# A change to a kernel

A Trainium2 kernel in raw Bass. Each change is traced through the code before it is run; then its result is given, and at the end why.

## The inputs

From the reference program:

~~~python
kernel_name = 'mk_adaln_attn_ffn_d1_seqx_r4_40f01f'
~~~

The reference program's inputs, by name, type and shape:

~~~text
x: float32 [2, 1024, 256]
fside_16xSxS_0: float32 [16, 1024, 1024]
cond_64: float32 [2, 64]
mask_BxS_bk0: bool [2, 1024]
L0_cond_g_in: float32 [256]
L0_cond_null_attn_bias: float32 [16]
L0_cond_Wq: float32 [256, 1024]
L0_cond_Wkv: float32 [256, 128]
L0_cond_Wo: float32 [1024, 256]
L0_cond_g_out: float32 [256]
L0_attn_Wq: float32 [32, 256]
L0_attn_bq: float32 [32]
L0_attn_Wk: float32 [32, 256]
L0_attn_bk: float32 [32]
L0_attn_Wv: float32 [256, 256]
L0_attn_bv: float32 [256]
L0_attn_gamma: float32 [1]
L0_cond2_wt: float32 [8, 256]
L0_cond2_wg: float32 [8, 64]
L0_cond2_w_gate: float32 [8, 256, 128]
L0_cond2_w_up: float32 [8, 256, 128]
L0_cond2_w_down: float32 [8, 128, 256]
L0_cond2_sw_gate: float32 [256, 256]
L0_cond2_sw_up: float32 [256, 256]
L0_cond2_sw_down: float32 [256, 256]
L0_ffn_w_router: float32 [256]
L0_ffn_w_block: float32 [256, 256]
~~~

## The kernel

This version passes the check below. Parts that the changes do not touch are left out, as marked.

~~~python
from contextlib import ExitStack
import concourse.bass as bass
from concourse import mybir
F32 = mybir.dt.float32
BF16 = mybir.dt.bfloat16
U8 = mybir.dt.uint8
ALU = mybir.AluOpType
ACT = mybir.ActivationFunctionType
AX_X = mybir.AxisListType.X
P = 128
B, N, D = 2, 1024, 256
TB = N // P
NT = B * TB
KD = D // P
CH = 512
NC_ = B * N // CH
H1, DH = 16, 64
NP1 = H1 // 2
H2, DQ, DV = 8, 4, 32
# ... lines 20 to 31 left out
I32 = mybir.dt.int32
# ... lines 33 to 77 left out
def program(nc, x, bias1, cond, mask, g_in, null_bias, wq1, wkv1, wo1, g_out, wq2T, bq2, wk2T, bk2, wv2T,
            bv2, gamma, wtT, wgT, w_gate, w_up, w_down, sw_gate, sw_up, sw_down, w_router, w_block, out):
    top = ExitStack()
    with top:
# ... lines 82 to 85 left out
        def tensor(stack, name, shape, dt=F32):
            return stack.enter_context(nc.sbuf_tensor(once(name), shape, dt))
        def psum(stack, name, shape, dt=F32):
            return stack.enter_context(nc.psum_tensor(once(name), shape, dt))
        sems = [0]
        def sem(stack, name):
            sems[0] += 1
            return stack.enter_context(nc.semaphore(name))
# ... lines 94 to 160 left out
        early_keys = tensor(top, "early_keys", [1, 1], mybir.dt.int32)
# ... lines 162 to 167 left out
        def mix_all():
            with ExitStack() as s2:
                V2 = tensor(s2, "V2", [P, NT, H2 * DV])
                OB = tensor(s2, "OB", [P, NT, H2 * DV])
                parts_dram = [nc.dram_tensor(f"parts_{n}", (3, H2 * DQ, B * N), BF16).ap() for n in "qk"]
                with ExitStack() as st:
                    W2 = [tensor(st, f"W2{n}", [P, KD, H2 * DQ]) for n in "qk"]
                    b2 = [tensor(st, f"b2{n}", [H2 * DQ, 1]) for n in "qk"]
                    Wv = tensor(st, "Wv", [P, KD, D])
                    bv_b = tensor(st, "bv_b", [P, D])
                    QF = [tensor(st, f"QF{n}", [H2 * DQ, B * N]) for n in "qk"]
                    RF = tensor(st, "RF", [H2 * DQ, B * N])
                    PA = [tensor(st, f"PA{n}", [H2 * DQ, 3, B * N], BF16) for n in "qk"]
# ... lines 181 to 188 left out
                    s_parts = [sem(st, f"s_parts{n}") for n in "qk"]
# ... lines 190 to 195 left out
                    def _(sp):
# ... lines 197 to 200 left out
                        sp.dma_start(bv_b[:, :], bv2.rearrange("(a n) -> a n", a=1).broadcast_to([P, D])).then_inc(s_w, 16)
# ... lines 202 to 206 left out
                    def _(pe):
# ... lines 208 to 218 left out
                        for n in range(2):
                            for c in range(NC_):
# ... lines 221 to 223 left out
                                for k in range(KD):
                                    mm = pe.matmul(psQ[m % 2][0:H2 * DQ, :], W2[n][:, k, :], FT[:, k, c * CH:(c + 1) * CH],
# ... lines 226 to 242 left out
                    def _(dve):
                        chain, after, count = own_results(dve, s_dve)
                        dve.wait_ge(s_w, 96)
                        for n in range(2):
                            for c in range(NC_):
                                dve.wait_ge(s_q, n * NC_ + c + 1)
                                dve.tensor_scalar(QF[n][:, c * CH:(c + 1) * CH], psQ[(n * NC_ + c) % 2][0:H2 * DQ, :],
                                                  b2[n][:, 0:1], float(DQ) ** -0.5 if n == 0 else 1.0,
# ... lines 251 to 261 left out
                        for t in range(NT):
                            dve.wait_ge(s_v, t + 1)
                            dve.tensor_tensor(V2[:, t, :], psV[t % 2][:, 0:D], bv_b[:, :], ALU.add).then_inc(s_vc, 1)
                with ExitStack() as st:
# ... lines 266 to 269 left out
                    KS = DQ * 6
# ... lines 271 to 311 left out
                    def _(sp):
                        def load(i):
                            for b in range(B):
                                wait(sp, s_done, (i - 1) * NU + (b + 1) * TB)
                                row = 0
                                for n, first in PAIRS:
                                    sp.dma_start(QA[b][row:row + n * DQ, :],
                                                 parts_dram[0][0:n, bass.ds(i * DQ, DQ), b * N:(b + 1) * N]
                                                 ).then_inc(qk_loaded[b], 16)
                                    for c in range(n):
                                        sp.dma_start(KA[b][row + c * DQ:row + (c + 1) * DQ, :],
                                                     parts_dram[1][first, bass.ds(i * DQ, DQ), b * N:(b + 1) * N]
                                                     ).then_inc(qk_loaded[b], 16)
                                    row += n * DQ
# ... lines 326 to 453 left out
                with ExitStack() as st:
                    gam = tensor(st, "gam", [P, 1])
# ... lines 456 to 459 left out
                    def _(sp):
                        sp.dma_start(gam[:, :], gamma.rearrange("(a n) -> a n", a=1).broadcast_to([P, 1])).then_inc(s_g, 16)
                    @blk.vector
                    def _(dve):
                        dve.wait_ge(s_g, 16)
                        for c in range(4):
                            s = slice(4 * c, 4 * c + 4)
                            dve.scalar_tensor_tensor(out=A[:, s, :], in0=OB[:, s, :], scalar=gam[:, 0:1], in1=A[:, s, :],
# ... lines 468 to 472 left out
        def mix_few():
# ... lines 474 to 479 left out
            with ExitStack() as st:
# ... lines 481 to 565 left out
                def _(pe):
# ... lines 567 to 576 left out
                    def project(n, hh):
                        for k in range(KD):
                            mm = pe.matmul(projected(n, hh)[:, :], W2x[n][:, k, hh, :], FT2[:, k, :],
# ... lines 580 to 584 left out
                    for n in range(2):
                        for hh in range(2):
                            for k in range(KD):
                                mm = pe.matmul(psT[0][:, 2 * n + hh:2 * n + hh + 1], W2x[n][:, k, hh, :], FTn[:, k, 0:1],
# ... lines 589 to 602 left out
                    def scores(s):
# ... lines 604 to 606 left out
                        for q in range(2):
                            for x, j in enumerate(js):
                                rows = slice(32 * j, 32 * j + DQ)
# ... lines 610 to 618 left out
                    for i in range(NR):
                        for k in range(KD):
                            mm = pe.matmul(psO[i // 2][:, (i % 2) * D:(i % 2 + 1) * D], FT2[:, k, i * P:(i + 1) * P],
                                           Wv2[:, k, :], start=k == 0, stop=k == KD - 1)
                        if i % 2:
                            mm.then_inc(s_v, 1)
                    for k in range(KD):
                        mm = pe.matmul(psT[0][:, 0:D], FTn[:, k, :], Wv2[:, k, :], start=k == 0, stop=k == KD - 1)
# ... lines 627 to 634 left out
                    for s in range(NSP + 2):
# ... lines 636 to 660 left out
                        if s == 5:
                            pe.wait_ge(z_dve, 3)
                            pe.matmul(psZ[:, :], ones8[:, :], M0[:, :, :].rearrange("h b d -> h (b d)"),
# ... lines 664 to 686 left out
                def _(act):
# ... lines 688 to 691 left out
                    for hh in range(2):
                        act.wait_ge(s_k, hh + 1)
                        act.activation(KE[:, hh, :], projected(1, hh)[:, :], ACT.Identity,
                                       bias=b2x[1][:, hh:hh + 1]).then_inc(s_ke, 1)
# ... lines 696 to 778 left out
                def _(dve):
                    chain, after, count = own_results(dve, s_dve)
                    dve.wait_ge(few_w, 16 * FEW_W)
                    chain(dve.tensor_scalar(b2h[:, :], b2x[0][:, :], float(DQ) ** -0.5, None, ALU.mult))
# ... lines 783 to 785 left out
                    def queries(hh):
                        dve.wait_ge(s_q, hh + 1)
                        dve.tensor_scalar(QE[:, hh, :], projected(0, hh)[:, :], float(DQ) ** -0.5, b2h[:, hh:hh + 1],
# ... lines 789 to 791 left out
                    chain(dve.scalar_tensor_tensor(out=QN[:, :], in0=psT[0][:, 0:2], scalar=float(DQ) ** -0.5, in1=b2h[:, :],
                                                   op0=ALU.mult, op1=ALU.add))
                    chain(dve.tensor_tensor(KN[:, :], psT[0][:, 2:4], b2x[1][:, :], ALU.add), True)
                    for hh in range(2):
                        chain(dve.tensor_scalar(QNb[:, hh, :], BD[:, hh, :], QN[:, hh:hh + 1], None, ALU.mult))
                        ins = dve.tensor_scalar(KNb[:, hh, :], BD[:, hh, :], KN[:, hh:hh + 1], None, ALU.mult)
# ... lines 798 to 827 left out
                    for g in range(2):
                        dve.wait_ge(s_v, g + 1)
                        dve.tensor_tensor(V2[:, 2 * g:2 * g + 2, :], psO[g][:, :].rearrange("p (i d) -> p i d", d=D),
                                          bv_b[:, :].unsqueeze(1).broadcast_to([P, 2, D]), ALU.add).then_inc(s_ve, 1)
                    dve.wait_ge(s_vn, 1)
                    dve.tensor_tensor(Vn[:, :], psT[0][:, 0:D], bv_b[:, :], ALU.add).then_inc(s_vne, 1)
                    def weights(g):
# ... lines 835 to 842 left out
                        chain(dve.tensor_scalar(rg[:, two, hs], rg[:, two, hs], gam[:, 0:1], None, ALU.mult), True)
# ... lines 844 to 856 left out
                    for s in range(NSP + 2):
# ... lines 858 to 893 left out
                        if s == 3:
# ... lines 895 to 899 left out
                            dve.tensor_tensor(M0[:, :, :], M0[:, :, :], mask8[:, :].unsqueeze(1).broadcast_to([H2, B, D]),
                                              ALU.mult).then_inc(z_dve, 1)
                        if s == 5:
                            dve.wait_ge(z_pe, 4)
                            chain(dve.scalar_tensor_tensor(out=CB[:, 0, :], in0=psZ[:, 0:D],
                                                           scalar=gam[:, 0:1], in1=A[:, 0, :], op0=ALU.mult, op1=ALU.add))
                            dve.scalar_tensor_tensor(out=CB[:, 1, :], in0=psZ[:, D:2 * D],
                                                     scalar=gam[:, 0:1], in1=A[:, 0, :], op0=ALU.mult, op1=ALU.add
# ... lines 908 to 913 left out
        def attend_few():
# ... lines 915 to 921 left out
            with ExitStack() as st:
                Wo = tensor(st, "Wo", [P, NP1, D])
                BI = tensor(st, "BI", [P, H1, WU])
# ... lines 925 to 927 left out
                NVd = tensor(st, "NVd", [P, NP1 * H1])
                ones16 = tensor(st, "ones16", [H1, P])
                xn = tensor(st, "xn", [P, NR, D])
                KT2 = tensor(st, "KT2", [P, B, W2])
                V1 = tensor(st, "V1", [P, NR, DH])
# ... lines 933 to 938 left out
                Pn = tensor(st, "Pn", [P, NR, H1])
                PnT = tensor(st, "PnT", [H1, NR * P])
                NVW = tensor(st, "NVW", [H1, D])
# ... lines 942 to 1000 left out
                def _(sp):
# ... lines 1002 to 1010 left out
                    sp.dma_start(Wq[:, :, 3 * P:], wq[:, :, 3 * P:]).then_inc(s_wqb, 16)
                    for g in range(1, 4):
                        bias(g)
                    for n, (w, bb) in enumerate(((wq2T, bq2), (wk2T, bk2))):
                        sp.dma_start(W2c[n][:, :, :, :, :], w.rearrange("(k p) (h j c) -> p k h j c", p=P, h=2, j=4)
                                     ).then_inc(few_w, 16)
                        sp.wait_ge(few_z, 1 + n)
                        for h in range(H2):
                            j = h % 4
                            sp.dma_start(b2x[n][32 * j:32 * j + DQ, h // 4:h // 4 + 1],
                                         bb[h * DQ:(h + 1) * DQ].rearrange("(c a) -> c a", a=1)).then_inc(few_w, 16)
                    sp.dma_start(Wv2[:, :, :], wv2T.rearrange("(k p) n -> p k n", p=P)).then_inc(few_w, 16)
                    sp.dma_start(bv_b[:, :], bv2.rearrange("(a n) -> a n", a=1).broadcast_to([P, D])).then_inc(few_w, 16)
                    sp.dma_start(gam[:, :], gamma.rearrange("(a n) -> a n", a=1).broadcast_to([P, 1])).then_inc(few_w, 16)
# ... lines 1025 to 1032 left out
                def _(pool):
# ... lines 1034 to 1040 left out
                    for n in range(2):
                        pool.memset(b2x[n][:, :], 0.0).then_inc(few_z, 1)
                    for n in range(2):
                        pool.memset(W2x[n][:, :, :, :], 0.0).then_inc(few_z, 1)
                    pool.memset(BD[:, :, :], 1.0).then_inc(few_z, 1)
                    pool.memset(mask8[:, :], 1.0).then_inc(few_z, 1)
                    pool.memset(ones8[:, :], 1.0).then_inc(few_z, 1)
                    pool.wait_ge(few_z, 7)
                    pool.affine_select(out=BD[:, :, :], in_=BD[:, :, :], compare_op=ALU.is_ge, fill=0.0, base=0,
                                       pattern=[[0, 2], [0, 2], [-32, 4]], channel_multiplier=1).then_inc(few_z, 1)
                    pool.wait_ge(few_z, 8)
                    pool.affine_select(out=BD[:, :, :], in_=BD[:, :, :], compare_op=ALU.is_ge, fill=0.0, base=DQ - 1,
                                       pattern=[[0, 2], [0, 2], [32, 4]], channel_multiplier=-1).then_inc(few_z, 1)
                    pool.wait_ge(few_z, 9)
                    for hh in range(2):
                        pool.memset(BD[:, hh, 4 * (1 - hh):4 * (2 - hh)], 0.0).then_inc(few_z, 1)
                    pool.affine_select(out=mask8[:, :], in_=mask8[:, :], compare_op=ALU.is_equal, fill=0.0, base=0,
                                       pattern=[[1, H2], [0, DV]], channel_multiplier=-1).then_inc(few_z, 1)
                    for d in range(ND):
                        p, b = d // B, d % B
                        U = UU[d % 3]
                        if d == 4:
                            pool.wait_ge(few_w, 16 * FEW_W)
                            for n in range(2):
                                for k in range(KD):
                                    ins = pool.tensor_copy(
                                        W2x[n][:, k, :, :].rearrange("p h (j r) -> p h j r", r=32)[:, :, :, 0:DQ],
                                        W2c[n][:, k, :, :, :])
# ... lines 1069 to 1079 left out
                def _(pe):
# ... lines 1081 to 1089 left out
                    for k in range(KD):
                        mm = pe.matmul(psS[2][:, :], Wx[:, k, 0:P], FT[:, k, 0:CH], start=k == 0, stop=k == KD - 1)
                    mm.then_inc(s_k, 1)
                    pe.wait_ge(s_wqa, 16)
                    def queries(p, to, n):
                        for k in range(KD):
                            mm = pe.matmul(to[:, 0:n], Wq[:, k, p * P:(p + 1) * P], FT[:, k, 0:n],
# ... lines 1097 to 1104 left out
                    def scores(d):
# ... lines 1106 to 1118 left out
                        for lo, w, qt in ((0, W1, 0), (W1, W2, 1)):
                            for he in range(2):
                                rows = slice(he * DH, (he + 1) * DH)
# ... lines 1122 to 1135 left out
                    for i in range(NR):
                        for k in range(KD):
                            mm = pe.matmul(psX[0][:, i * DH:(i + 1) * DH], FT[:, k, i * P:(i + 1) * P],
                                           Wx[:, k, P:P + DH], start=k == 0, stop=k == KD - 1)
                    mm.then_inc(s_v, 1)
                    for j in range(ND + 1):
# ... lines 1142 to 1146 left out
                        if j >= 1:
# ... lines 1148 to 1155 left out
                            for he in range(2):
                                to = psX[d % 2][he * DH:(he + 1) * DH, :]
# ... lines 1158 to 1163 left out
                            if nq < ND:
                                if j == 1:
                                    pe.wait_ge(s_wqb, 16)
                                for k in range(KD):
                                    mm = pe.matmul(psX[d % 2][:, KQ:CH], Wq[:, k, (nq // B) * P:(nq // B + 1) * P],
                                                   FT[:, k, (nq % B) * KQ:(nq % B + 1) * KQ],
                                                   start=k == 0, stop=k == KD - 1)
                            elif nq == ND:
                                pe.wait_ge(s_wo, 16)
                                pe.wait_ge(s_nvw, 1)
                                for p in range(NP1):
                                    mm = pe.matmul(psX[d % 2][0:H1, KQ:CH], NVd[:, p * H1:(p + 1) * H1], Wo[:, p, :],
# ... lines 1176 to 1194 left out
                    for i in range(NR):
                        mm = pe.transpose(psT[0][0:H1, i * P:(i + 1) * P], Pn[:, i, :], ident[:, :])
# ... lines 1197 to 1206 left out
                def _(act):
# ... lines 1208 to 1215 left out
                    act.activation(KT2[:, :, 1:W2], psS[2][:, :].rearrange("p (b n) -> p b n", b=B), ACT.Copy,
                                   scale=float(DH) ** -0.5).then_inc(s_ke, 1)
                    act.wait_ge(s_q0, 1)
                    act.copy(Q0[:, 0:2, :].rearrange("p a n -> p (a n)"), psX[0][:, :]).then_inc(s_qa, 1)
                    for j in range(-1, ND + 1):
# ... lines 1221 to 1238 left out
                        if j >= 1:
# ... lines 1240 to 1246 left out
                            if d + QPRE == ND:
                                act.copy(NVW[:, :], psX[d % 2][0:H1, KQ:CH]).then_inc(nvw_done, 1)
# ... lines 1249 to 1251 left out
                    act.copy(PnT[:, :], psT[0][0:H1, :]).then_inc(pnt_done, 1)
# ... lines 1253 to 1256 left out
                def _(dve):
# ... lines 1258 to 1284 left out
                    m8 = mask_b[:, :, :].bitcast(U8)
# ... lines 1286 to 1292 left out
                    for c in (0, W1):
                        chain(dve.tensor_copy(BI[:, :, c], nb_b[:, :]))
                    dve.tensor_scalar(KT2[:, :, 0], nkv_c[:, 0:1].broadcast_to([P, B]), float(DH) ** -0.5, None, ALU.mult
                                      ).then_inc(s_kn, 1)
                    dve.wait_ge(s_nvd, 1)
                    for he in range(2):
                        rows = slice(he * DH, (he + 1) * DH)
                        ins = dve.tensor_copy(NVd[rows, he::H1 + 2], nkv_c[rows, 1:2].broadcast_to([DH, NP1]))
# ... lines 1301 to 1314 left out
                    for j in range(-2, ND + 1):
# ... lines 1316 to 1339 left out
                        if d == 0:
                            dve.wait_ge(s_v, 1)
                            dve.tensor_copy(V1[:, :, :].rearrange("p i d -> p (i d)"), psX[0][:, 0:NR * DH]).then_inc(s_ve, 1)
# ... lines 1343 to 1354 left out
        def attend_all(s1):
            KT = tensor(s1, "KT", [G + 1, B * N])
            V1 = tensor(s1, "V1", [P, NT, DH])
            NSC = tensor(s1, "NSC", [P, H1, B, TB])
            nv_b = tensor(s1, "nv_b", [P, DH])
            causal = tensor(s1, "causal", [P, P])
            with ExitStack() as st:
                Wkv = tensor(st, "Wkv", [P, KD, 2 * DH])
                Wq = tensor(st, "Wq", [P, KD, H1 * DH])
                Gn = tensor(st, "Gn", [P, KD, H1])
                prod = tensor(st, "prod", [P, KD, H1, DH])
                nk_b = tensor(st, "nk_b", [P, DH])
                nb_b = tensor(st, "nb_b", [P, H1])
                mask_w = tensor(st, "mask_w", [G + 1, B * N // 4], mybir.dt.int32)
# ... lines 1369 to 1387 left out
                psN = psum(st, "psN", [P, NT, H1])
                blk = st.enter_context(nc.Block())
                @blk.sync
                def _(sp):
# ... lines 1392 to 1396 left out
                    sp.dma_start(Wq[:, :, :], wq1.rearrange("(k p) n -> p k n", p=P)).then_inc(s_w, 16)
# ... lines 1398 to 1400 left out
                def _(act):
                    small = [(nk_b[:, :], cond[0:1, :].broadcast_to([P, G])),
                             (nv_b[:, :], cond[1:2, :].broadcast_to([P, G])),
                             (nb_b[:, :], null_bias.rearrange("(a h) -> a h", a=1).broadcast_to([P, H1])),
# ... lines 1405 to 1420 left out
                def _(pool):
# ... lines 1422 to 1427 left out
                    for k in range(KD):
                        pool.tensor_tensor(prod[:, k, :, :], Wq[:, k, :].rearrange("p (h d) -> p h d", h=H1),
                                           nk_b[:, :].unsqueeze(1).broadcast_to([P, H1, DH]), ALU.mult
                                           ).then_inc(s_prod, 1)
                @blk.vector
                def _(dve):
# ... lines 1434 to 1449 left out
                    chain(dve.tensor_scalar(nb_b[:, :], nb_b[:, :], -1.0, None, ALU.mult))
# ... lines 1451 to 1454 left out
                    for c in range(2):
                        dve.wait_ge(s_v, c + 1)
                        chain(dve.tensor_copy(V1[:, c * TB:(c + 1) * TB, :],
                                              psV[:, c, :].rearrange("p (t d) -> p t d", d=DH)))
                    dve.wait_ge(s_ns, 1)
                    for b in range(B):
                        chain(dve.scalar_tensor_tensor(
                            out=NSC[:, :, b, :].rearrange("p h t -> p t h"), in0=psN[:, b * TB:(b + 1) * TB, :],
                            scalar=-float(DH) ** -0.5, in1=nb_b[:, :].unsqueeze(1).broadcast_to([P, TB, H1]),
                            op0=ALU.mult, op1=ALU.add))
                @blk.tensor
                def _(pe):
# ... lines 1467 to 1478 left out
                    for c in range(NC_):
                        if c >= 2:
                            pe.wait_ge(s_kcopy, c - 1)
                        for k in range(KD):
                            mm = pe.matmul(psK[c % 2][0:DH, :], Wkv[:, k, 0:DH], FT[:, k, c * CH:(c + 1) * CH],
                                           start=k == 0, stop=k == KD - 1)
                        mm.then_inc(s_k, 1)
                    for t in range(NT):
                        for k in range(KD):
                            mm = pe.matmul(psV[:, t // TB, (t % TB) * DH:(t % TB + 1) * DH],
                                           FT[:, k, t * P:(t + 1) * P], Wkv[:, k, DH:2 * DH],
# ... lines 1490 to 1498 left out
            def attend_in(s_at, kb0):
# ... lines 1500 to 1511 left out
                with ExitStack() as st:
# ... lines 1513 to 1522 left out
                    tmp = [tensor(st, f"tmp{b}", [P, nq, DH]) for b in range(B)]
                    ON = [tensor(st, f"ON{s}", [P, B, nq, 2 * DH]) for s in range(UNR)]
                    psS = [psum(st, f"psS{i}", [P, 2 * CH]) for i in range(2)]
                    psT = [psum(st, f"psTt{i}", [P, 4, P]) for i in range(2)]
                    psO = [psum(st, f"psO{b}", [P, TB, DH]) for b in range(B)]
# ... lines 1528 to 1567 left out
                    def _(pool):
                        with pool.Fori(0, LOOPS) as i:
                            for j in range(-2, NU + 5):
# ... lines 1571 to 1578 left out
                                if 0 <= e < NU and units[e]["last"] and units[e]["b"] == B - 1:
# ... lines 1580 to 1582 left out
                                    for b in range(B):
                                        pool.tensor_tensor(tmp[b][:, :, :],
                                                           nv_b[:, :].unsqueeze(1).broadcast_to([P, nq, DH]),
                                                           en[:, g, b, :].unsqueeze(2).broadcast_to([P, nq, DH]),
# ... lines 1587 to 1698 left out
                    def _(dve):
# ... lines 1700 to 1706 left out
                        with dve.Fori(0, LOOPS) as i:
                            at = 0
                            for j in range(-2, NU + 5):
                                if j + 1 < NU and j >= -1:
                                    while at <= units[j + 1]["ring"]:
                                        item = ring[at]
                                        dve.wait_ge(s_done, i * NR + at + 1 + NR)
                                        if item[0] == "q":
                                            _, s, b = item
                                            for he in range(2):
                                                ins = dve.tensor_scalar(qT[s][he][0:DH, b, :],
                                                                        psS[at % 2][he * DH:(he + 1) * DH, 0:NQ],
                                                                        float(DH) ** -0.5, None, ALU.mult)
# ... lines 1720 to 1750 left out
                                if 0 <= e < NU and units[e]["last"] and units[e]["b"] == B - 1:
# ... lines 1752 to 1768 left out
                                        dve.wait_ge(t_done[v["slot"]], i * per_slot[v["slot"]] + v["n"]
                                                    - per_slot[v["slot"]] + CR["t"])
                                    for b in range(B):
                                        ins = dve.tensor_tensor(ON[s][:, b, :, he * DH:(he + 1) * DH], tmp[b][:, :, :],
                                                                rs[:, g, b, :].unsqueeze(2).broadcast_to([P, nq, DH]),
                                                                ALU.mult)
                                    ins.then_inc(fin_done, 1)
                                for h in steps[j]:
                                    if h["slot"] == 1:
                                        copy_out(dve, i, h, dve.tensor_copy)
                with ExitStack() as st:
                    y0 = tensor(st, "y0", [P, D])
                    tiles = [b * TB + qt for b in range(B) for qt in range(kb0, TB)]
                    Wo = tensor(st, "Wo", [P, NP1, D])
                    g_out_b = tensor(st, "g_out_b", [P, D])
                    s_wo = sem(st, "s_wo")
                    nvT = tensor(st, "nvT", [P, P])
                    nv_c = tensor(st, "nv_c", [P, 1])
                    s_nv = sem(st, "s_nv")
                    s_nvT = sem(st, "s_nvT")
                    s_y = sem(st, "s_y")
                    s_e = sem(st, "s_e")
                    s_dve = sem(st, "s_dve")
                    s_var = sem(st, "s_var")
                    s_std = sem(st, "s_std")
                    s_n = sem(st, "s_n")
                    s_a = sem(st, "s_a")
                    psY = [psum(st, f"psY{i}", [P, CH]) for i in range(4)]
                    blk = st.enter_context(nc.Block())
                    todo = tiles + ([0] if kb0 else [])
                    same = [b * TB + qt for b in range(B) for qt in range(kb0)][1:]
                    @blk.sync
                    def _(sp):
                        sp.dma_start(g_out_b[:, :], g_out.rearrange("(a h) -> a h", a=1).broadcast_to([P, D])).then_inc(s_wo, 16)
                        sp.dma_start(Wo[:, :, :], wo1.rearrange("(k p) n -> p k n", p=P)).then_inc(s_wo, 16)
                        for c in range(2):
                            sp.dma_start(nv_c[c * DH:(c + 1) * DH, :], cond[1:2, :].rearrange("a d -> d a")).then_inc(s_nv, 16)
                        sp.wait_ge(s_nv, 32)
                    @blk.tensor
                    def _(pe):
                        pe.wait_ge(s_wo, 32)
                        for n, t in enumerate(todo):
                            if n >= 4:
                                pe.wait_ge(s_e, n - 3)
                            null = n >= len(tiles)
                            if null:
                                pe.wait_ge(s_nvT, 1)
                            for k in range(NP1):
                                w = nvT[:, :] if null else OT[:, k, t * P:(t + 1) * P]
                                mm = pe.matmul(psY[n % 4][:, 0:D], w, Wo[:, k, :], start=k == 0, stop=k == NP1 - 1)
                            mm.then_inc(s_y, 1)
                    @blk.scalar
                    def _(act):
                        for n, t in enumerate(todo):
                            act.wait_ge(s_y, n + 1)
                            act.copy(A[:, t, :], psY[n % 4][:, 0:D]).then_inc(s_e, 1)
                        act.wait_ge(s_var, 1)
                        act.activation(std[:, :], half_v[:, :], ACT.Sqrt).then_inc(s_std, 1)
                        if kb0:
                            act.wait_ge(s_a, len(todo))
                            for t in same:
                                act.copy(A[:, t, :], A[:, 0, :])
                    @blk.gpsimd
                    def _(pool):
                        for n, t in enumerate(todo):
                            pool.wait_ge(s_n, n + 1)
                            pool.tensor_tensor(A[:, t, :], A[:, t, :], g_out_b[:, :], ALU.mult).then_inc(s_a, 1)
                    @blk.vector
                    def _(dve):
                        chain, after, count = own_results(dve, s_dve)
                        dve.wait_ge(s_nv, 32)
                        dve.tensor_copy(nvT[:, :], nv_c[:, 0:1].broadcast_to([P, P])).then_inc(s_nvT, 1)
                        for n, t in enumerate(todo):
                            dve.wait_ge(s_e, n + 1)
                            chain(dve.bn_stats(stats[:, t, :], A[:, t, :]))
                        after()
                        for t in todo:
                            chain(dve.bn_aggr(mv[:, t, :], stats[:, t, :]))
                        rstd_steps(dve, s_var, s_std, chain, after)
                        for t in todo:
# ... lines 1849 to 1866 stand in the diff
            s_id = sem(st, "s_id")
            s_seen = sem(st, "s_seen")
            blk = st.enter_context(nc.Block())
            @blk.sync
            def _(sp):
                sp.dma_start(mask_w[:, :, :], mask.unsqueeze(0)).then_inc(s_m, 16)
                xv = x.rearrange("b (t p) d -> p (b t) d", p=P)
                for b in range(B):
                    late_t = slice(b * TB + TB - 2, b * TB + TB)
                    sp.dma_start(X[:, late_t, :], xv[:, late_t, :]).then_inc(s_xr, 16)
                wkv = wkv1.rearrange("(k p) n -> p k n", p=P)
                sp.dma_start(Wx[:, :, 0:DH], wkv[:, :, 0:DH]).then_inc(s_wx, 16)
                sp.dma_start(Wx[:, :, DH:3 * DH], wkv[:, :, :]).then_inc(s_wx, 16)
                sp.dma_start(Wq[:, :, 0:3 * P], wq1.rearrange("(k p) n -> p k n", p=P)[:, :, 0:3 * P]).then_inc(s_wqa, 16)
            @blk.scalar
            def _(act):
                act.dma_start(g_in_c[:, :], g_in.rearrange("(k p) -> p k", p=P), allow_slow_non_contiguous=True).then_inc(s_small, 16)
                for he in range(2):
                    act.dma_start(nkv_c[he * DH:(he + 1) * DH, :], cond.rearrange("r d -> d r"),
                                  allow_slow_non_contiguous=True).then_inc(s_small, 16)
                act.dma_start(nb_b[:, :], null_bias.rearrange("(a h) -> a h", a=1).broadcast_to([P, H1])).then_inc(s_small, 16)
                act.dma_start(mask_b[:, :, :], mask[:, (TB - 2) * P // 4:].unsqueeze(0).broadcast_to([P, B, 2 * P // 4])
                              ).then_inc(s_mask, 16)
            @blk.gpsimd
            def _(pool):
                pool.memset(ident[:, :], 0.0).then_inc(s_id, 1)
                pool.memset(wt32[:, :, :], 0.0)
                pool.memset(wg32[:, :], 0.0)
                pool.wait_ge(s_id, 1)
                pool.affine_select(out=ident[:, :], in_=ident[:, :], compare_op=ALU.not_equal, fill=1.0,
                                   base=0, pattern=[[-1, P]], channel_multiplier=1)
            @blk.vector
            def _(dve):
                dve.wait_ge(s_m, 16)
                dve.tensor_reduce(seen[:, :], mask_w[:, :, 0:(TB - 2) * P // 4], mybir.AxisListType.XY, ALU.max
                                  ).then_inc(s_seen, 1)
                dve.wait_ge(s_seen, 1)
                dve.tensor_scalar(early_keys[:, :], seen[:, :], 0.0, None, ALU.is_gt)
# ... lines 1905 to 1927 stand in the diff
                    sp.wait_ge(s_small, 16 * N_SMALL)
                    sp.wait_ge(s_mask, 16)
                    sp.wait_ge(s_wx, 32)
                    sp.wait_ge(s_wqa, 16)
            with ExitStack() as s1:
                attend_all(s1)
            mix_all()
            with ExitStack() as st:
                PZ = tensor(st, "PZ", [P, D + 1])
                blk = st.enter_context(nc.Block())
                @blk.gpsimd
                def _(pool):
                    pad_row(pool, PZ)
                @blk.sync
# ... lines 1942 to 1948 stand in the diff
            s_ys = [sem(s3, f"s_ys{i}") for i in range(RING)]
            Y = tensor(s3, "Y", [P, NT, D])
            WB = tensor(s3, "WB", [P, KD, D])
            s_wb = sem(s3, "s_wb")
            with ExitStack() as st:
                TT = CH // P
                NS_ = SM // P
                JOBS = [(c, m) for c in range(NC_) for m in range(NS_)]
                NJ = len(JOBS)
                SA = tensor(st, "SA", [P, CH])
                LK = [tensor(st, f"LK{i}", [P, CH]) for i in range(2)]
                HH = [tensor(st, f"HH{i}", [P, CH]) for i in range(2)]
                LT = tensor(st, "LT", [P, CH])
                cgs = tensor(st, "cgs", [P, 1])
                L = tensor(st, "L", [P, NT, E])
                R1 = tensor(st, "R1", [P, NT])
                EQ = tensor(st, "EQ", [P, NT, E])
                best = tensor(st, "best", [P, NT])
                top_s = tensor(st, "top_s", [P, 2, NT])
                MM = tensor(st, "MM", [P, 2, NT, E])
                MS = tensor(st, "MS", [P, NT, E])
                tri = tensor(st, "tri", [P, E, E])
                upper = tensor(st, "upper", [P, P])
                ones = tensor(st, "ones", [P, P])
                same = tensor(st, "same", [P, E])
                earlier = tensor(st, "earlier", [P, NT, E])
                exp_i = tensor(st, "exp_i", [P, NT], I32)
                exp_f = tensor(st, "exp_f", [P, NT])
                first_w = tensor(st, "first_w", [P, E])
                fill_f = tensor(st, "fill_f", [P, NT])
                blk_i = tensor(st, "blk_i", [1, NBK], I32)
                blk_f = tensor(st, "blk_f", [1, NBK])
                TOT = tensor(st, "TOT", [P, P])
                CMP = tensor(st, "CMP", [P, E, NT])
                BEF = tensor(st, "BEF", [P, E, E])
                nbk = tensor(st, "nbk", [P, E])
                bof = tensor(st, "bof", [P, E])
                SLB = tensor(st, "SLB", [P, NT, E])
                SL = tensor(st, "SL", [P, 2, NT, E])
                SF = tensor(st, "SF", [P, 2, NT])
                SI = tensor(st, "SI", [P, 2, NT], I32)
                EBC = tensor(st, "EBC", [1, NBK, E])
                EBF = tensor(st, "EBF", [1, NBK])
                EBI = tensor(st, "EBI", [1, NBK], I32)
                XB = [tensor(st, f"XB{i}", [P, SUB, D + 1]) for i in range(RING)]
                YB = [tensor(st, f"YB{i}", [P, SUB, D]) for i in range(RING)]
                IB = tensor(st, "IB", [P, NBK, SUB], I32)
                XT = [tensor(st, f"XT{i}", [P, KD, SLOTS]) for i in range(2)]
                HT = [tensor(st, f"HT{i}", [P, SLOTS]) for i in range(2)]
                YR = [tensor(st, f"YR{i}", [P, TT, 2, D]) for i in range(2)]
                wr_c = tensor(st, "wr_c", [P, KD])
                wr_m = tensor(st, "wr_m", [P, KD, P])
                SR = tensor(st, "SR", [P, B, N])
                SC = tensor(st, "SC", [P, NT])
                low = tensor(st, "low", [P, P])
                one_b = tensor(st, "one_b", [P, 1], BF16)
                GT = [[tensor(st, f"GT{i}{q}", [P, (TB - q) * P], BF16) for q in range(TB)] for i in range(1)][0]
                eqj = tensor(st, "eqj", [P, 4, P])
                cnt = tensor(st, "cnt", [P, NT, 2])
                need = tensor(st, "need", [P, TB])
                rank = tensor(st, "rank", [P, NT])
                sel = tensor(st, "sel", [P, NT])
                nsel = tensor(st, "nsel", [P, NT])
                GE = X
                Z = WGU[:, :, :, :].rearrange("p k e m -> p (k e m)").rearrange("p (t d) -> p t d", d=D)
                psG = [psum(st, f"psG{i}", [P, CH]) for i in range(2)]
                psU = [psum(st, f"psU{i}", [P, CH]) for i in range(2)]
                psY = [psum(st, f"psY{i}", [P, TT, D]) for i in range(2)]
                s_con = sem(st, "s_con")
                s_same = sem(st, "s_same")
                s_earlier = sem(st, "s_earlier")
                s_tr = sem(st, "s_tr")
                s_fa = sem(st, "s_fa")
                s_fd = sem(st, "s_fd")
                s_lte = sem(st, "s_lte")
                s_dve = sem(st, "s_dve")
                s_pe = sem(st, "s_pe")
                PE_GUIDED, PE_LOGITS, PE_TURNED, PE_TOTAL, PE_PLACES = 1, 2, 3, 4, 5
                s_route = sem(st, "s_route")
                GUIDES, READ, SHIFTED, MARKED, TOTALS, SLOTTED, SLOT_IDS, EXPERT_IDS = range(1, 9)
# ... lines 2029 to 2079 left out
                def used(i, b):
# ... lines 2081 to 2312 left out
                def _(act):
# ... lines 2314 to 2321 left out
                    for i in range(NBK + 3):
# ... lines 2323 to 2335 left out
                        if b >= 0:
                            act.wait_ge(bd_done, b + 1)
                            if b >= RING:
                                act.wait_ge(s_ys[b % RING], used(b % RING, b - RING))
# ... lines 2340 to 2516 left out
def kernel(**inputs):
# ... lines 2518 to 2522 left out
    for name, short in _NAMES.items():
# ... lines 2524 to 2527 left out
        if a.dtype == np.bool_:
            a = a.view(np.int32)
# ... lines 2530 to 2535 left out
~~~

## The check

Each version is built for the chip and then run in the instruction-level simulator with its race detector on. The run must end, and the outputs must be finite and agree with the reference within bounds. A version can fail by a data race, a semaphore race, a deadlock, NaN or inf, wrong values, a read of memory that it has not written, or a refusal by the build. The simulator fills memory that was never written with NaN and refuses most reads of bytes that still belong to an earlier tile.

## Change 1, to the kernel above

~~~diff
--- before.py
+++ after.py
@@ -1849,18 +1849,17 @@
                             dve.tensor_scalar(A[:, t, :], A[:, t, :], mv[:, t, 0:1], rstd[:, t:t + 1],
                                               ALU.subtract, ALU.mult).then_inc(s_n, 1)
             attend_in(s1, 0)
-        sf = ExitStack()
-        Wx = tensor(sf, "Wx", [P, KD, 3 * DH])
-        Wq = tensor(sf, "Wq", [P, KD, H1 * DH])
-        mask_b = tensor(sf, "mask_b", [P, B, 2 * P // 4], mybir.dt.int32)
-        nb_b = tensor(sf, "nb_b", [P, H1])
-        nkv_c = tensor(sf, "nkv_c", [P, 2])
+        def first_operands(stack):
+            return (tensor(stack, "Wx", [P, KD, 3 * DH]), tensor(stack, "Wq", [P, KD, H1 * DH]),
+                    tensor(stack, "mask_b", [P, B, 2 * P // 4], mybir.dt.int32), tensor(stack, "nb_b", [P, H1]),
+                    tensor(stack, "nkv_c", [P, 2]))
         s_small = sem(top, "s_small")
         s_mask = sem(top, "s_mask")
         s_wx = sem(top, "s_wx")
         s_wqa = sem(top, "s_wqa")
         N_SMALL = 4
         with ExitStack() as st:
+            Wx, Wq, mask_b, nb_b, nkv_c = first_operands(st)
             mask_w = tensor(st, "mask_w", [1, B, N // 4], mybir.dt.int32)
             seen = tensor(st, "seen", [1, 1])
             s_m = sem(st, "s_m")
@@ -1905,23 +1904,7 @@
         early = nc.values_load(early_keys[0:1, 0:1], min_val=0, max_val=1)
         free = nc.snapshot_sems()
         sems[0] = 0
-        with nc.If(early == 0):
-            with sf:
-                W2c = [tensor(sf, f"W2c{n}", [P, KD, 2, 4, DQ]) for n in "qk"]
-                W2x = [tensor(sf, f"W2x{n}", [P, KD, 2, P]) for n in "qk"]
-                b2x = [tensor(sf, f"b2x{n}", [P, 2]) for n in "qk"]
-                b2h = tensor(sf, "b2h", [P, 2])
-                Wv2 = tensor(sf, "Wv2", [P, KD, D])
-                bv_b = tensor(sf, "bv_b", [P, D])
-                gam = tensor(sf, "gam", [P, 1])
-                BD = tensor(sf, "BD", [P, 2, H2])
-                mask8 = tensor(sf, "mask8", [H2, D])
-                ones8 = tensor(sf, "ones8", [H2, P])
-                attend_few()
-                mix_few()
-        used, sems[0] = sems[0], 0
-        nc.restore_sems(free)
-        with nc.Else():
+        with nc.If(early != 0):
             with nc.Block() as blk:
                 @blk.sync
                 def _(sp):
@@ -1942,7 +1925,24 @@
                 def _(sp):
                     pad_slots(sp, PZ)
                     sp.wait_ge(s_pre, 16)
-        for n in range(used - sems[0]):
+        general, sems[0] = sems[0], 0
+        nc.restore_sems(free)
+        with nc.Else():
+            with ExitStack() as sf:
+                Wx, Wq, mask_b, nb_b, nkv_c = first_operands(sf)
+                W2c = [tensor(sf, f"W2c{n}", [P, KD, 2, 4, DQ]) for n in "qk"]
+                W2x = [tensor(sf, f"W2x{n}", [P, KD, 2, P]) for n in "qk"]
+                b2x = [tensor(sf, f"b2x{n}", [P, 2]) for n in "qk"]
+                b2h = tensor(sf, "b2h", [P, 2])
+                Wv2 = tensor(sf, "Wv2", [P, KD, D])
+                bv_b = tensor(sf, "bv_b", [P, D])
+                gam = tensor(sf, "gam", [P, 1])
+                BD = tensor(sf, "BD", [P, 2, H2])
+                mask8 = tensor(sf, "mask8", [H2, D])
+                ones8 = tensor(sf, "ones8", [H2, P])
+                attend_few()
+                mix_few()
+        for n in range(max(general - sems[0], 0)):
             sem(top, f"spare{n}")
         with ExitStack() as s3:
             W2 = tensor(s3, "W2", [P, 2, NT])
~~~

### Trace

1. Diff inventory.
 - Hunk 1: the stack `sf` and its five tensors (`Wx`, `Wq`, `mask_b`, `nb_b`, `nkv_c`) go. `first_operands(stack)` allocates the same five shapes in the same order, and is called with `st`, the stack of the prefetch block, ahead of `mask_w` and `seen`.
 - Hunk 2: `nc.If(early == 0)` with the few-key body goes from this place. `nc.If(early != 0)` now heads the general body. The accounting `used, sems[0] = sems[0], 0` and `restore_sems(free)` leave this place.
 - Hunk 3: after the general body come `general, sems[0] = sems[0], 0`, `restore_sems(free)` and `nc.Else()`. The few body then opens a new `sf`, calls `first_operands(sf)`, allocates `W2c` through `ones8` and calls `attend_few` and `mix_few`. The spare loop counts `max(general - sems[0], 0)`.

2. Branch condition. `early_keys` is written by `tensor_scalar(..., 0.0, None, ALU.is_gt)` and loaded with `min_val=0, max_val=1`. With value 0, the old code took the few body through `early == 0`; the new code fails `early != 0` and takes the `Else`, again few. With value 1, both take the general body. The routing is unchanged. `nc.Else()` follows `If` with only Python-side bookkeeping between, as before.

3. Semaphore accounting. Is the set after the branches safe? Let F be the few count and G the general count, both starting from `free`. Before, the state at the end was that of G, with F - G spares, so the later code started past max(F, G). Now the state at the end is that of F, with G - F spares when positive. For F = 30, G = 80: 50 spares, later semaphores start past 80. For F = 80, G = 30: `max(-50, 0)` = 0, start past 80. That starting point is unchanged, so the semaphore limit is no nearer. `s_small`, `s_mask`, `s_wx` and `s_wqa` are taken from `top` before the snapshot, so neither branch can be handed them.

4. Prefetch block. The Sync and Scalar queues issue loads into the tensors now owned by `st`: `Wx` twice on `s_wx` (32), `Wq[:, :, 0:3 * P]` on `s_wqa` (16), four small loads on `s_small` (64), `mask_b` on `s_mask` (16). The block's printed waits cover only `s_m`, `s_seen` and `s_id`. The loads may be in flight when `st` closes. Before the change their destinations stayed allocated in `sf`; now all five are released while possibly unfinished.

5. Could a later write in the general branch collide? Its first block has `sp.wait_ge(s_small, 16 * N_SMALL)`, 64 against 4 increments of 16, then `s_mask` 16, `s_wx` 32 and `s_wqa` 16. The Trainium skill's DMA page says that the full increment means all data has landed. The next tensors belong to `attend_all`, after that block. Nothing is allocated between the release and this wait. The moved body keeps those waits, so the late writes do not meet the new owners there.

6. Few branch, addresses. At the release the allocator returns to the level it had before `first_operands(st)`. `mask_w` and `seen` lay after the five, and no SBUF tensor of `top` is allocated in between. The general body's tensors live on `s1` or inner stacks, closed by the start of `Else`. With stack order the second call yields equal offsets: `Wx` 2·192·4 = 1536 bytes per partition, `Wq` 2·1024·4 = 8192, `mask_b` 2·64·4 = 512, `nb_b` 64, `nkv_c` 8. Physical bytes therefore probably coincide, and the space peaks do not grow: the prefetch holds the same set, and the few body holds the same set as before.

7. Few branch, ownership. Who writes the new tensors under their new handles before the first reads?
 - `Wx`: the Tensor engine reads `Wx[:, k, 0:P]` and `Wx[:, k, P:P + DH]`. The printed writers are the two loads of the prefetch block, through the old handle. The printed part of `attend_few` has none, and its semaphore `s_wx` is produced in the prefetch.
 - `Wq`: `pe.wait_ge(s_wqa, 16)` guards `Wq[:, k, p * P:(p + 1) * P]`, whose columns 0 to 383 were loaded only through the old handle. `attend_few` itself loads just `Wq[:, :, 3 * P:]`.
 - `mask_b`: read by `mask_b[:, :, :].bitcast(U8)`; its load names the old tensor.
 - `nb_b` and `nkv_c`: read by `tensor_copy(BI[:, :, c], nb_b[:, :])` and by the `KT2[:, :, 0]` instruction; loaded only before the branch.
 The Python names in the closures are rebound to the second set before `attend_few()`, so every one of these reads goes through a second-generation tensor.

8. Is that difference closed by a line? The `s_wqa` wait orders time, not ownership: it proves that the bytes hold the weights, but those bytes were written for a tensor whose stack has ended. The check states that most reads of bytes still belonging to an earlier tile are refused. No printed instruction transfers or rewrites the first 384 columns of `Wq` after the second allocation. If the simulator judged only by address, the values would be right, since step 6 gives the same offsets. Under the stated rule, the first read of `Wx` or a neighbour in `attend_few` is stale-owner data.

9. Is the few branch run? The drawn mask is not printed. A draw with an early key set would run only the general body, where nothing of step 7 matters: `attend_all` allocates and loads its own `Wq` with `sp.dma_start(Wq[:, :, :], ...)`. The left-out lines of `attend_few` could also reload a small operand, but the split of `Wq` at `3 * P` shows that the prefetch is still relied upon.

10. Remaining places. `mask_w` and `seen` are read only inside their block. `early_keys` is on `top`, outside the recycled range. `BD`, `mask8`, `ones8`, `b2x` and `W2x` keep their memsets in `attend_few`, while `W2c`, `Wv2`, `bv_b` and `gam` keep their loads there. No new engine operand appears.

11. Weighing. The branch routing, semaphore count and general path hold. The fault met first would be the handoff of prefetched data across a released and re-created set of five tensors. Timing is covered by the waits, so a race is less likely than a stale-owner read. The forecast is a refused read in the few branch, with real doubt because the addresses coincide and an address-only memory would let it pass.

Verdict before the run: it reads memory that it has not written, or goes out of bounds (chance of passing: 46 in 100).

### Result

The version read memory that it had not written, or went out of bounds.

~~~text
RuntimeError: Attempt to read data for sbuf tensor mask_b_2 (id: 102) accessed memory that's potentially conflicting with
  - mask_b_1 (line 87, 
~~~

## Trying a fix

Steps 7 and 8 found this: `mask_b_2` (id 102) is the `sf` copy, `mask_b_1` the `st` copy that the load wrote. The message is cut at line 87, inside `tensor`. All five operands share the slip; loading them inside `Else` gives each read handle its own writer.

~~~diff
--- before.py
+++ after.py
@@ -1860,5 +1860,4 @@
         N_SMALL = 4
         with ExitStack() as st:
-            Wx, Wq, mask_b, nb_b, nkv_c = first_operands(st)
             mask_w = tensor(st, "mask_w", [1, B, N // 4], mybir.dt.int32)
             seen = tensor(st, "seen", [1, 1])
@@ -1874,17 +1873,7 @@
                     late_t = slice(b * TB + TB - 2, b * TB + TB)
                     sp.dma_start(X[:, late_t, :], xv[:, late_t, :]).then_inc(s_xr, 16)
-                wkv = wkv1.rearrange("(k p) n -> p k n", p=P)
-                sp.dma_start(Wx[:, :, 0:DH], wkv[:, :, 0:DH]).then_inc(s_wx, 16)
-                sp.dma_start(Wx[:, :, DH:3 * DH], wkv[:, :, :]).then_inc(s_wx, 16)
-                sp.dma_start(Wq[:, :, 0:3 * P], wq1.rearrange("(k p) n -> p k n", p=P)[:, :, 0:3 * P]).then_inc(s_wqa, 16)
             @blk.scalar
             def _(act):
                 act.dma_start(g_in_c[:, :], g_in.rearrange("(k p) -> p k", p=P), allow_slow_non_contiguous=True).then_inc(s_small, 16)
-                for he in range(2):
-                    act.dma_start(nkv_c[he * DH:(he + 1) * DH, :], cond.rearrange("r d -> d r"),
-                                  allow_slow_non_contiguous=True).then_inc(s_small, 16)
-                act.dma_start(nb_b[:, :], null_bias.rearrange("(a h) -> a h", a=1).broadcast_to([P, H1])).then_inc(s_small, 16)
-                act.dma_start(mask_b[:, :, :], mask[:, (TB - 2) * P // 4:].unsqueeze(0).broadcast_to([P, B, 2 * P // 4])
-                              ).then_inc(s_mask, 16)
             @blk.gpsimd
             def _(pool):
@@ -1909,8 +1898,5 @@
                 @blk.sync
                 def _(sp):
-                    sp.wait_ge(s_small, 16 * N_SMALL)
-                    sp.wait_ge(s_mask, 16)
-                    sp.wait_ge(s_wx, 32)
-                    sp.wait_ge(s_wqa, 16)
+                    sp.wait_ge(s_small, 16)
             with ExitStack() as s1:
                 attend_all(s1)
@@ -1931,4 +1917,20 @@
             with ExitStack() as sf:
                 Wx, Wq, mask_b, nb_b, nkv_c = first_operands(sf)
+                with nc.Block() as blk:
+                    @blk.sync
+                    def _(sp):
+                        wkv = wkv1.rearrange("(k p) n -> p k n", p=P)
+                        sp.dma_start(Wx[:, :, 0:DH], wkv[:, :, 0:DH]).then_inc(s_wx, 16)
+                        sp.dma_start(Wx[:, :, DH:3 * DH], wkv[:, :, :]).then_inc(s_wx, 16)
+                        sp.dma_start(Wq[:, :, 0:3 * P], wq1.rearrange("(k p) n -> p k n", p=P)[:, :, 0:3 * P]).then_inc(s_wqa, 16)
+                    @blk.scalar
+                    def _(act):
+                        act.wait_ge(s_small, 16)
+                        for he in range(2):
+                            act.dma_start(nkv_c[he * DH:(he + 1) * DH, :], cond.rearrange("r d -> d r"),
+                                          allow_slow_non_contiguous=True).then_inc(s_small, 16)
+                        act.dma_start(nb_b[:, :], null_bias.rearrange("(a h) -> a h", a=1).broadcast_to([P, H1])).then_inc(s_small, 16)
+                        act.dma_start(mask_b[:, :, :], mask[:, (TB - 2) * P // 4:].unsqueeze(0).broadcast_to([P, B, 2 * P // 4])
+                                      ).then_inc(s_mask, 16)
                 W2c = [tensor(sf, f"W2c{n}", [P, KD, 2, 4, DQ]) for n in "qk"]
                 W2x = [tensor(sf, f"W2x{n}", [P, KD, 2, P]) for n in "qk"]
~~~

The five loads now name the tensors that `attend_few` reads. Its totals stay 64 on `s_small`, 16 on `s_mask`, 32 on `s_wx` and 16 on `s_wqa`; `g_in_c` is still loaded before the branch, and the general body waits only for its 16. No semaphore or space is added. The risk is a left-out read that relied on the earlier issue, or a fault hidden behind this one; a pass is likelier. Chance of passing: 82 in 100.

The patched version passed the check.

The pass confirms the few branch with loads and reads through one set of handles; the patched version was not run on a chip. The patch cures the fault and gives up loading the five operands ahead of the branch, with the change's `first_operands(st)` call. "The five loads" miscounts: seven loads fill the five operands. That all five shared the slip rests partly on left-out lines; the message shows only `mask_b`.

## Why change 1 failed

By the stated check, ownership goes by tensor: a new handle over the same bytes does not inherit what the old one wrote. Before the change, a single set on `sf` served from prefetch to use.

A chip has no record of tensor names. With equal offsets the failing version would read the loaded bytes, so only the checker objects. That is inferred from allocation order; the allocator is not printed.

The trace in hindsight. The forecast was right. Steps 7 and 8 decided it. One detail is false: step 4 counts all four small loads among the loads into the tensors now owned by `st`, but the load of `g_in_c` is one of them and `g_in_c` is not in the set of five; of the small loads, the two for `nkv_c` and the one for `nb_b` write that set. The forecast does not rest on it. The sizes recount to 1536, 8192, 512, 64 and 8 bytes, and the small loads to 4 × 16 = 64.

Step 6 inferred equal offsets from an allocator that is not printed; the named conflict shows overlap, not every offset. Step 9 left open whether the few-key body runs and whether left-out lines reload small operands. The refused read shows that the body ran and that `mask_b` was not safely rewritten before that read; for `nb_b` and `nkv_c` the second question stays open, since the patched version loads them in the `Else` body anyway. Step 11's doubt about an address-only memory is settled: the simulator tracks the owning tensor.

To carry over. When a change splits one long-lived allocation into two scoped ones of the same shapes, check for each operand whether its load and its reads use the same tensor handle. Equal addresses and a satisfied semaphore wait do not satisfy the simulator's ownership check.
